# A change to a kernel

A Trainium2 kernel in Tile. Each change is traced through the code before it is run; then its result is given, and at the end why.

## The kernel

This version passes the check below. Parts that the changes do not touch are left out, as marked.

~~~python
from contextlib import ExitStack
import concourse.bass as bass
import concourse.tile as tile
from concourse import mybir
from concourse._compat import with_exitstack
from concourse.masks import make_identity
F32 = mybir.dt.float32
BF16 = mybir.dt.bfloat16
I32 = mybir.dt.int32
U16 = mybir.dt.uint16
AF = mybir.ActivationFunctionType
ALU = mybir.AluOpType
PSUM = bass.MemoryType.PSUM
DRAM = bass.MemoryType.DRAM
P = 128
EPS = 1e-5
GRP = 52
SUB = 4
RUNS = 4
RED = 8
# ... lines 21 to 39 left out
):
    nc = tc.nc
    N, D = x.shape
    H = w1aT.shape[1]
    E = src.shape[0]
    NT = E // P
# ... lines 46 to 48 left out
    RUN = NS // RUNS
    NPAD = NS - NT
    W = D + 2
    const = ctx.enter_context(tc.tile_pool(name="const", bufs=1))
    dram = ctx.enter_context(tc.tile_pool(name="dram", bufs=1, space=DRAM))
# ... lines 54 to 56 left out
    ep = by_edge.enter_context(tc.tile_pool(name="edge", bufs=1))
# ... lines 58 to 63 left out
    iota_i = const.tile([P, P], I32, name="iota_i")
    nc.gpsimd.iota(iota_i, pattern=[[1, P]], base=0, channel_multiplier=0)
    iota = const.tile([P, P], F32, name="iota")
    nc.vector.tensor_copy(iota, iota_i)
    diff_i = const.tile([P, P], I32, name="diff_i")
    nc.gpsimd.iota(diff_i, pattern=[[1, P]], base=0, channel_multiplier=-1)
    before = const.tile([P, P], F32, name="before")
    nc.vector.tensor_scalar(before, diff_i, 0.0, None, op0=ALU.is_gt)
    ones = const.tile([P, P], F32, name="ones")
# ... lines 73 to 94 left out
        nc.scalar.dma_start(t, bass.AP(tensor=ap.tensor, offset=ap.offset, ap=[[0, P], [1, ap.shape[0]]]))
# ... lines 96 to 102 left out
    ahead = 2
# ... lines 104 to 121 left out
    hi = ep.tile([P, NT], BF16, name="hi")
# ... lines 123 to 134 left out
        nc.vector.scalar_tensor_tensor(idx, a, float(NS), b, op0=ALU.mult, op1=ALU.add)
    with tc.tile_pool(name="sort", bufs=1) as sp, tc.tile_pool(name="sort_ps", bufs=1, space=PSUM) as spp:
# ... lines 137 to 143 left out
        cnt = sp.tile([P, NB], F32, name="cnt")
# ... lines 145 to 149 left out
        ps = spp.tile([P, 2, NB], F32, name="cnt_ps")
# ... lines 151 to 158 left out
        tiles = sp.tile([P, NB], F32, name="tiles")
# ... lines 160 to 168 left out
        part_f = sp.tile([P, 1], F32, name="part_f")
        nc.vector.tensor_copy(part_f, part_i)
        nc.vector.tensor_scalar(lastidx, last, part_f, None, op0=ALU.add)
        pads = sp.tile([P, NB], F32, name="pads")
        nc.vector.scalar_tensor_tensor(pads, tiles, float(P), total, op0=ALU.mult, op1=ALU.subtract)
# ... lines 174 to 201 left out
    with (
        tc.tile_pool(name="slot", bufs=2) as slp,
        tc.tile_pool(name="slot1", bufs=1) as slp1,
        tc.tile_pool(name="orow", bufs=2) as op,
        tc.tile_pool(name="ew", bufs=3) as ew,
        tc.tile_pool(name="eps", bufs=2, space=PSUM) as eps_p,
# ... lines 208 to 210 left out
        state = {"i": 0}
# ... lines 212 to 215 left out
            slot = slp1.tile([P, n], F32, name="slot", padded_shape=[P, CH * GRP])
# ... lines 217 to 243 left out
            orow = op.tile([P, GRP, W], F32, name="orow")
# ... lines 245 to 292 left out
    with (
        tc.tile_pool(name="rd", bufs=3) as rp,
        tc.tile_pool(name="rd_ps", bufs=6, space=PSUM) as rpp,
    ):
        was = None
        for t0 in range(0, RUN, RED):
            rt = rp.tile([P, RUNS, RED, W], F32, name="rt")
            nc.sync.dma_start(rt, rows_v[:, :, t0 : t0 + RED, :])
            oh = rp.tile([P, RUNS, RED, P], F32, name="oh")
# ... lines 302 to 324 left out
    with (
        tc.tile_pool(name="node1", bufs=1) as n1,
        tc.tile_pool(name="nw", bufs=3) as nw,
        tc.tile_pool(name="nw_ps", bufs=2, space=PSUM) as nps,
    ):
        for b in range(NB):
            nc.gpsimd.indirect_dma_start(
                out=agg[:, b, :],
                out_offset=None,
# ... lines 334 to 377 left out
            st = nw.tile([P, SUB, 6], F32, name="st")
# ... lines 379 to 382 left out
        nc.scalar.activation(rstd, mv[:, :, 1], AF.Sqrt, bias=eps)
        nc.vector.reciprocal(rstd, rstd)
        for b in range(NB):
            nc.vector.tensor_scalar(
                y[:, b, :], y[:, b, :], mv[:, b, 0:1], rstd[:, b : b + 1], op0=ALU.subtract, op1=ALU.mult
            )
        nc.sync.dma_start(out[: NF * P].rearrange("(b p) f -> p b f", p=P), y[:, :NF, :])
        nc.sync.dma_start(out[NF * P :], y[:REM, NF, :])
# ... lines 391 to 408 stand in the diff
EARLY = 14
# ... lines 410 to 417 stand in the diff
@with_exitstack
def fast_path(
    ctx: ExitStack,
    tc: tile.TileContext,
# ... lines 422 to 440 left out
):
    nc = tc.nc
    D, N = xT.shape
    H = w1aT.shape[1]
    NT = srcT.shape[1]
    E = NT * P
    NB = N // P + 1
    NGR = NT // NG
    REM = N - (NB - 1) * P
    NE = len(EPOCHS)
    W = H + 2
# ... lines 452 to 458 stand in the diff
    class Epoch:
        pass
    class Step:
# ... lines 462 to 472 stand in the diff
    def low_of(b, n, first=0):
        _, mean, dev = edges_of(b, n, first)
        return max(0, int(mean - dev)) // P
# ... lines 476 to 482 stand in the diff
        return max(0, int(mean - dev)) * QUAD // P
    def own_of(b, nodes, k, lo, hi_):
        g = order[k]
        return max(
            0, min((g + hi_ / BLK) * N / NGR, b * P + nodes) - max((g + lo / BLK) * N / NGR, b * P)
        )
    epochs, at_blk = [], 0
    for e, n in enumerate(EPOCHS):
        ep_ = Epoch()
        ep_.first, ep_.end = at_blk, at_blk + n
        at_blk += n
        blks = range(ep_.first, ep_.end)
# ... lines 495 to 501 stand in the diff
        ep_.low = by_bin(low_of(0, n, ep_.first), low_of(NB - 1, n, ep_.first))
        ep_.steps, lo = [], by_bin(0, 0)
        for t in FULL if e == 0 else ():
            at = next(k for k in range(n) if low_of(0, k) >= t)
            hi_ = by_bin(t, low_of(NB - 1, at))
            ep_.steps.append(Step(ep_, at, lo, hi_))
            lo = hi_
        assert all(a <= b for a, b in zip(lo, ep_.low))
        ep_.steps.append(Step(ep_, ep_.end, lo, ep_.cap))
        epochs.append(ep_)
    steps = [st for ep_ in epochs for st in ep_.steps]
    qep = Epoch()
    qep.first, qep.end = JOIN_FROM, JOIN_TO
# ... lines 515 to 521 stand in the diff
    qep.steps, lo = [], by_bin(0, 0)
    for t in FULLQ:
        at = next(k for k in range(qep.end + 1) if quads_low(0, k) >= t)
        hi_ = by_bin(t, quads_low(NB - 1, at))
        qep.steps.append(Step(qep, at, lo, hi_))
        lo = hi_
    assert all(a <= b for a, b in zip(lo, qep.low))
# ... lines 529 to 535 stand in the diff
    PADT = max(c - l for ep_ in epochs[:BUFS] for c, l in zip(ep_.cap, ep_.low))
    PADT = max(PADT, max(c - l for c, l in zip(qep.cap, qep.low)))
    STRIDE = max(epochs[0].cap) * P
    for e, ep_ in enumerate(epochs[BUFS:]):
        assert all(a >= b for a, b in zip(epochs[e % BUFS].cap, ep_.cap))
    const = ctx.enter_context(tc.tile_pool(name="fconst", bufs=1))
    dram = ctx.enter_context(tc.tile_pool(name="fdram", bufs=1, space=DRAM))
    buffers = [dram.tile([NB * STRIDE, W], F32, name=f"rows{i}") for i in range(BUFS)]
    for e, ep_ in enumerate(epochs):
        ep_.rows = buffers[e % BUFS]
    qep.rows = dram.tile([(NQ + NREST) * QUAD, W], F32, name="quads")
# ... lines 547 to 549 left out
    ep = by_edge.enter_context(tc.tile_pool(name="fedge", bufs=1))
    base_i = const.tile([1, NGR], I32, name="base_i")
    nc.sync.dma_start(base_i, first.rearrange("(o g) -> o g", o=1))
    rt_all = ep.tile([P, READS, RD * W], F32, name="rt")
    rts = [rt_all[:, i, :].rearrange("p (t f) -> p t f", f=W) for i in range(READS)]
    def lent(i, n):
        return rt_all.rearrange("p i f -> p (i f)")[:, i : i + n]
# ... lines 557 to 568 left out
    w1x_t = const.tile([D + 1, H], F32, name="w1x_t")
# ... lines 570 to 572 left out
    mvs = const.tile([P, MV, H], F32, name="mv")
    nc.scalar.dma_start(mvs[:D], w1aT[D:, None, :].to_broadcast([D, MV, H]))
    mv = [mvs[:, i, :] for i in range(MV)]
# ... lines 576 to 586 stand in the diff
    part_i = const.tile([P, 1], I32, name="part_i")
    nc.gpsimd.iota(part_i, pattern=[[0, 1]], base=0, channel_multiplier=1)
    part_f = const.tile([P, 1], F32, name="part_f")
    nc.vector.tensor_copy(part_f, part_i)
    nc.gpsimd.memset(near[: D + 1], 1.0)
    for e, ep_ in enumerate(epochs):
        ep_.tot = const.tile([P, 2 * HALF], F32, name=f"tot{e}")
    win_i = const.tile([1, NGR], I32, name="win_i")
    nc.vector.tensor_scalar(win_i, base_i, float(N - WIN), None, op0=ALU.min)
    hi = ep.tile([P, NT], BF16, name="hi")
    lo = ep.tile([P, NT], BF16, name="lo")
    rowidx = ep.tile([P, RING * NG], I32, name="rowidx")
    def bins(c0, c1):
# ... lines 600 to 612 left out
    with (
        tc.tile_pool(name="orow", bufs=1) as op,
        tc.tile_pool(name="oh", bufs=3) as ohp,
        tc.tile_pool(name="node", bufs=4) as nodep,
        tc.tile_pool(name="cps", bufs=1, space=PSUM) as cpp,
        tc.tile_pool(name="slotp", bufs=1, space=PSUM) as slpp,
        tc.tile_pool(name="sps", bufs=2, space=PSUM) as spp,
        tc.tile_pool(name="hps", bufs=3, space=PSUM) as hp,
    ):
        by_slot = ctx.enter_context(ExitStack())
# ... lines 623 to 629 stand in the diff
        ]
        join_oh = shared[:, QROWS * QUAD * W :][:, : JOIN * QUAD * P].rearrange("p (t q) -> p t q", t=JOIN)
        for r in orows:
            nc.gpsimd.memset(r[:, :, H], 1.0)
        rhss = [rp.tile([P, NG * P], F32, name=f"rhs{i}") for i in range(EDGES)]
        def edges(g):
            nc.sync.dma_start(rhss[g % EDGES][:D, :], edgeT[:, g * NG * P : (g + 1) * NG * P])
        dst_i = lent(2 * NT, NG * P)[:NGR].bitcast(I32)
        rel = lent(2 * NT + NG * P, NG * P // 2)[:NGR].bitcast(BF16)
# ... lines 639 to 657 left out
        def y_rows(b_lo, b_hi):
            for b0 in range(b_lo, b_hi, SUB):
                n = min(SUB, b_hi - b0)
                ps = hp.tile([P, SUB, H], F32, name="h_ps")
                for j in range(n):
                    b = b0 + j
                    nc.tensor.matmul(
                        ps[:, j, :], zT[: D + 1, b * P : (b + 1) * P], w1x_t, start=True, stop=True
                    )
                nc.scalar.copy(part[:, b0 : b0 + n, :H], ps[:, :n, :])
                if b0 + n == NB or (b0 + n) % (4 * SUB) == 0:
                    c0 = b0 // (4 * SUB) * (4 * SUB)
                    nc.scalar.dma_start(yv[:, c0 : b0 + n, :], part[:, c0 : b0 + n, :H])
# ... lines 671 to 693 stand in the diff
        nc.vector.scalar_tensor_tensor(
            before_w, diff_i, 0.0, eye_b, op0=ALU.is_gt, op1=ALU.add
        )
        state = {"rt": 0, "bad": 3}
# ... lines 698 to 705 stand in the diff
        none_b = const.tile([P, 2 * HALF], BF16, name="none_b")
        nc.vector.memset(none_b, 0.0)
        NBAD = 14 + 5 * NE + 2 * len(FULL) + 2 * len(FULLQ)
        bad = const.tile([P, NBAD], F32, name="bad")
        nc.vector.memset(bad, 0.0)
# ... lines 711 to 720 stand in the diff
                    quad_ramp[:, g, :], ramp, float(QUAD), BIG + g, op0=ALU.mult, op1=ALU.add
                )
# ... lines 723 to 734 stand in the diff
            )
            nc.vector.tensor_scalar(t, t, float(QUAD * NQ), None, op0=ALU.add)
        places = {}
        def place(lo, hi_):
            if (lo, hi_) not in places:
                places[lo, hi_] = const.tile([P, hi_ - lo], F32, name=f"place{lo}_{hi_}")
                for t0, n in tiles_of(lo, hi_):
                    at = slp.tile([P, 1], F32, name="at")
# ... lines 743 to 759 left out
        def wrong(tot, tiles, sign, pool):
            for b0, b1 in ((0, NB - 1), (NB - 1, NB)):
                if tiles[b0] > 0:
                    over = pool.tile([P, NB], F32, name="over")
                    nc.vector.tensor_scalar(
                        over[:, b0:b1], tot[:, b0:b1], float(tiles[b0] * P), None, op0=sign, op1=ALU.add,
                        accum_out=bad[:, state["bad"] :][:, :1],
                    )
                    state["bad"] += 1
        def tiles_of(lo, hi_):
            t0 = lo
            while t0 < hi_:
                n = -(-(hi_ - t0) // -(-(hi_ - t0) // RD))
                yield t0, n
                t0 += n
        hads = {}
# ... lines 776 to 827 stand in the diff
                v = ps[:, i, : HALF * t].rearrange("p (b t) -> p b t", t=t)
# ... lines 829 to 834 stand in the diff
            c0 = k * BLK
            at = (k - ep_.first) % SEG * BLK
            if at == 0:
                m = min(ep_.end - k, SEG) * BLK
                state["bin"] = slp1.tile([P, SEG * BLK], F32, name="bin_at")[:, :m]
# ... lines 840 to 846 stand in the diff
            nc.vector.tensor_reduce(
                row, v[:, :, :, :n].rearrange("p i b t -> p t i b"), axis=mybir.AxisListType.XY, op=ALU.max
            )
            def by_now(t):
                nc.vector.tensor_copy(t.rearrange("p (i b) -> p i b", i=2), v[:, :, :, n])
            nc.vector.scalar_tensor_tensor(
                rowidx[:, k % RING * BLK + j0 : (k % RING + 1) * BLK], row, BIG + STRIDE - 1,
                state["bin"][:, at + j0 : at + BLK], op0=ALU.min, op1=ALU.add,
# ... lines 855 to 865 left out
            if k + 1 == ep_.end:
                by_now(ep_.tot)
                unused(ep_)
                if (ep_.end - ep_.first) * BLK > 255:
                    most = slp.tile([P, 2 * HALF], F32, name="most")
                    nc.vector.tensor_scalar(
                        most, hads[k][:, :, n], 255.5, None, op0=ALU.is_gt, op1=ALU.add,
                        accum_out=bad[:, state["bad"] :][:, :1],
                    )
# ... lines 875 to 903 stand in the diff
                wrong(now, qep.low, ALU.is_gt, slp)
            for st in qep.steps[:-1]:
                if k + 1 == st.at:
                    now = slp1.tile([P, 2 * HALF], F32, name="full")
                    quads_now(now)
                    wrong(now, st.hi, ALU.is_lt, slp)
            if k + 1 == qep.end:
                quads_now(qtot)
                over = slp.tile([P, 1], F32, name="over_q")
                nc.vector.tensor_scalar(
                    over, most_q, float(QUAD * P), None, op0=ALU.is_gt, op1=ALU.add,
                    accum_out=bad[:, state["bad"] :][:, :1],
# ... lines 916 to 954 stand in the diff
                all_of = dst[g * NG * P : (g + 1) * NG * P].rearrange("(o e) -> o e", o=1)
                s = nc.sync.dma_start(rhs[D:, :].bitcast(I32), all_of.to_broadcast([WIN, NG * P]))
                edges(g)
                with tc.issue_after(s.ins):
                    w = nc.sync.value_load(win_i[0:1, g : g + 1], min_val=0, max_val=N - WIN)
                nc.sync.dma_start(near[:D, g, :], xT[:, bass.ds(w, WIN)])
                return rhs, None, mv[g % MV]
            edges(g)
            half = NG * P // 2
            rel = rhs[D:, :].bitcast(BF16).rearrange("p (h e) -> p h e", h=2)[:, :, half:]
            s = nc.sync.dma_start(
                rel, relt[g : g + 1, :].rearrange("o (h e) -> o h e", h=2).to_broadcast([WIN, 2, half])
            )
            with tc.issue_after(s.ins):
                w = nc.sync.value_load(win_i[0:1, g : g + 1], min_val=0, max_val=N - WIN)
# ... lines 970 to 977 stand in the diff
                    op=ALU.is_equal,
                )
                return
            nc.vector.tensor_tensor(
                rhs[D:, :].rearrange("p (h e) -> p h e", h=2), rel,
                in_win[D:, :, None].to_broadcast([WIN, 2, NG * P // 2]), op=ALU.is_equal,
            )
        def window(g):
            ps = hp.tile([P, H], F32, name="h_ps")
# ... lines 987 to 990 left out
        def hidden(k, parts):
            orow = orows[k % ROWS]
            rhs, _, m = made[k]
            for k0, n in parts:
                ps = hp.tile([P, SUB, H], F32, name="h_ps")
                for j in range(n):
                    c = k0 + j
                    done[k, c] = nc.tensor.matmul(
                        ps[:, j, :], rhs[:, c * P : (c + 1) * P], m, start=True, stop=True
                    ).ins.name
                nc.scalar.activation(orow[:, k0 : k0 + n, :H], ps[:, :n, :], AF.Relu)
# ... lines 1002 to 1032 stand in the diff
                    out=ep_.rows,
                    out_offset=bass.IndirectOffsetOnAxis(
                        ap=rowidx[:, k % RING * BLK + j : k % RING * BLK + j + 1], axis=0
                    ),
                    in_=orow[:, j, :W],
                    in_offset=None,
                )
                tc.declare_no_dep(s.ins, group=f"slots{e}", reason="each slot is written once")
# ... lines 1041 to 1043 left out
                later = (min(k + LEAD, NGR - 1), pace.get(j))
                if later in done:
                    tc.add_manual_dep(
                        s.ins, done[later],
                        mybir.DependencyInfo(mybir.DependencyClass.Sync, mybir.DependencyReason.DATA),
                        reason="first-layer rows are kept ahead of the scatters",
# ... lines 1050 to 1055 left out
                if k == EARLY and j == 0:
                    for c in cleared:
                        tc.add_manual_dep(
                            s.ins, c.name,
                            mybir.DependencyInfo(mybir.DependencyClass.Sync, mybir.DependencyReason.DATA),
                            reason="edges may have these slots",
                        )
        cleared, qcleared, scattered = [], [], {}
# ... lines 1064 to 1083 left out
        def read(k, st, b0, nb, t0, n):
            rt = rts[state["rt"] % READS][:, : nb * n, :]
            state["rt"] += 1
            v = rows_of(st.epoch)[b0 : b0 + nb, t0 * P : (t0 + n) * P, :]
            s = nc.sync.dma_start(
                rt.rearrange("p (b t) f -> p b (t f)", b=nb), v.rearrange("b (p t) f -> p b (t f)", p=P)
            )
            if st is not st.epoch.steps[-1]:
                for j in range(st.at, k + 1):
# ... lines 1093 to 1099 stand in the diff
                tc.add_manual_dep(
                    s.ins, scattered[t],
                    mybir.DependencyInfo(mybir.DependencyClass.Sync, mybir.DependencyReason.DATA),
                    reason="edges that may have these slots",
                )
            return rt
        def nodes_of(st, reads):
            ep_ = st.epoch
            res, at_tile = ohp.tile([P, TILES, P], F32, name="oh"), 0
            for b0, nb, t0, n, rt in reads:
                node = rt[:, :, H + 1]
                if ep_.masked and st is ep_.steps[-1] and t0 + n > ep_.low[b0]:
                    rest = int(b0 == NB - 1)
                    at = (0 if rest else b0 * (st.hi[b0] - st.lo[b0])) + t0 - st.lo[b0]
# ... lines 1114 to 1125 left out
        def summed(st, reads, oh, of_bin, bins=None):
# ... lines 1127 to 1149 left out
        def groups_of(st):
            res, bins_, tiles = [], 0, 0
            for b, nb, t0, n in reads_of(st):
                c = nb * (st.hi[b] - st.lo[b])
                if t0 == st.lo[b]:
                    if not res or bins_ + nb > SUMS or tiles + c > TILES:
                        res.append([])
                        bins_, tiles = 0, 0
                    bins_, tiles = bins_ + nb, tiles + c
# ... lines 1159 to 1179 left out
        def sum_first():
# ... lines 1181 to 1183 left out
            g.ps = spp.tile([P, SUMS, H + 1], F32, name="sum_ps")
# ... lines 1185 to 1198 left out
        epoch_of = [ep_ for ep_ in epochs for _ in range(ep_.end - ep_.first)]
# ... lines 1200 to 1232 left out
        in_order = ctx.enter_context(ExitStack())
        in_order.enter_context(
            tc.manual_schedule(
                engines={
                    mybir.EngineType.PE, mybir.EngineType.Activation, mybir.EngineType.DVE, mybir.EngineType.SP
                }
            )
        )
# ... lines 1241 to 1247 stand in the diff
            if k + 3 < NGR:
                made[k + 3] = group(k + 3)
            due = len(issued) + len(marked) + len(to_issue)
# ... lines 1251 to 1269 stand in the diff
                window(k + 2)
            if k == NEAR - 6:
                load_x()
                load_dst()
            if k + 2 < NGR:
                columns(k + 2)
                ahead = bins_of(k + 2)
            if joined(k - 1):
# ... lines 1278 to 1312 left out
            if 0 <= k - PRE < -(-NB // SUB):
                nodes_ahead((k - PRE) * SUB)
            if k in clears:
                clear(*clears[k])
            issue(k)
            g = sum_first() if due > 0 else None
            if k + 1 < NGR:
# ... lines 1320 to 1327 stand in the diff
                issue(k)
            if k >= LEAD:
                scatter(k - LEAD)
            for i in range(1, due):
# ... lines 1332 to 1351 left out
        with tc.tile_pool(name="nw", bufs=3) as nw:
# ... lines 1353 to 1383 left out
                    st = nw.tile([P, SUMS, 6], F32, name="st")
# ... lines 1385 to 1394 left out
                    off = nw.tile([P, SUMS], F32, name="off")
# ... lines 1396 to 1446 left out
def kernel(**inputs):
# ... lines 1448 to 1456 left out
    of = (np.asarray(order_of(src.size // (P * NG)))[:, None] * (P * NG) + np.arange(P * NG)).reshape(-1)
# ... lines 1458 to 1482 left out
    with tile.TileContext(nc) as tc:
        with tc.tile_pool(name="flag", bufs=1) as fp:
# ... lines 1485 to 1492 left out
~~~

## The check

Each version is built for the chip and then run in the instruction-level simulator with its race detector on. The run must end, and the outputs must be finite and agree with the reference within bounds. A version can fail by a data race, a semaphore race, a deadlock, NaN or inf, wrong values, a read of memory that it has not written, or a refusal by the build. The simulator fills memory that was never written with NaN and refuses most reads of bytes that still belong to an earlier tile. Tile gives a tile its slot at its first write; tiles of one tag take their slots in the order in which the code first writes them, while other ready work may be reordered; a deadlock over slots is found when the kernel is built.

## Change 1, to the kernel above

~~~diff
--- before.py
+++ after.py
@@ -391,18 +391,18 @@
 NG = 13
 WIN = 64
 STEP = 77
-EPOCHS = (104, 12, 4, 4)
+EPOCHS = (102, 14, 4, 4)
 NEAR = 8
 Y_AHEAD = 32
 HEAD = 117
-FULL = (4, 7, 10, 12, 15, 18)
+FULL = (5, 8, 10, 12, 14, 16)
 BIG = 2.0**20
 LATE = 4
 BUFS = 3
 RD = 6
 SUMS, TILES = 3, 12
 SEG = 9
-PRE = 14
+PRE = 100
 RING = 8
 ROWS, EDGES, READS = 5, 4, 9
 SPREAD = 4.8
@@ -410,8 +410,9 @@
 CLEAR = 4
 LEAD = 2
 JOIN, QUAD, QROWS = 3, 4, 3
-JOIN_FROM, JOIN_TO = 5, 104
-FULLQ = (2, 3, 5)
+JOIN_FROM, JOIN_TO = 5, 102
+TWICE_FROM, TWICE_TO, TWICE_ROWS = 8, 41, 5
+FULLQ = (4, 6, 7)
 FAR = -1000.0
 def order_of(ngr):
     return [i * STEP % ngr for i in range(ngr)]
@@ -452,7 +453,6 @@
     BLK = NG
     HALF = -(-NB // 2)
     T = BLK + 1
-    DIR = BLK - JOIN
     TJ = T + 1
     order = order_of(NGR)
     assert NT % NG == 0 and NGR == sum(EPOCHS) and HEAD % BLK == 0 and sorted(order) == list(range(NGR))
@@ -462,11 +462,17 @@
         def __init__(self, epoch, at, lo, hi):
             self.epoch, self.at, self.lo, self.hi = epoch, at, lo, hi
     def joined(k):
-        return JOIN_FROM <= k < JOIN_TO
+        if not JOIN_FROM <= k < JOIN_TO:
+            return 0
+        return 2 if TWICE_FROM <= k < TWICE_TO else 1
+    def direct(k):
+        return BLK - JOIN * joined(k)
+    join_at = [sum(joined(j) for j in range(k)) for k in range(NGR + 1)]
+    NJOIN = join_at[-1]
     def by_bin(of_bin, of_rest):
         return [of_bin] * (NB - 1) + [of_rest]
     def edges_of(b, n, first=0):
-        tiles = sum(DIR if joined(k) else BLK for k in range(first, first + n))
+        tiles = sum(direct(k) for k in range(first, first + n))
         nodes = min(N, (b + 1) * P) - b * P
         mean = tiles * P * nodes * (1 / N - 1 / E)
         return nodes, mean, SPREAD * mean**0.5
@@ -476,7 +482,7 @@
     def quads_of(b, n):
         nodes = min(N, (b + 1) * P) - b * P
         mean = JOIN * P * nodes * (1 / N - 1 / E)
-        n = sum(joined(k) for k in range(n))
+        n = join_at[n]
         return nodes, n * (mean + (QUAD - 1) / 2) / QUAD, SPREAD * (n * (mean + (QUAD * QUAD - 1) / 12)) ** 0.5 / QUAD
     def quads_low(b, n):
         _, mean, dev = quads_of(b, n)
@@ -495,7 +501,7 @@
         taken = order[ep_.first : ep_.end]
         def top_of(b):
             nodes, mean, dev = edges_of(b, n, ep_.first)
-            own = sum(own_of(b, nodes, k, JOIN if joined(k) else 0, BLK) for k in blks)
+            own = sum(own_of(b, nodes, k, JOIN * joined(k), BLK) for k in blks)
             rest = E % N if b == NB - 1 and NGR - 1 in taken else 0
             return -(-int(mean + own + rest + dev + 2 * SPREAD) // P)
         ep_.cap = by_bin(max(top_of(b) for b in range(NB - 1)), top_of(NB - 1))
@@ -515,7 +521,7 @@
     assert JOIN_TO == EPOCHS[0]
     def quads_top(b):
         nodes, mean, dev = quads_of(b, qep.end)
-        own = sum(own_of(b, nodes, k, 0, JOIN) for k in range(qep.first, qep.end))
+        own = sum(own_of(b, nodes, k, 0, JOIN * joined(k)) for k in range(qep.first, qep.end))
         return -(-int(mean + (own + 2 * SPREAD) / QUAD + dev + 1) * QUAD // P)
     qep.cap = by_bin(max(quads_top(b) for b in range(NB - 1)), quads_top(NB - 1))
     qep.low = by_bin(quads_low(0, qep.end), quads_low(NB - 1, qep.end))
@@ -529,7 +535,7 @@
     qep.steps.append(Step(qep, qep.end, lo, qep.cap))
     QSTRIDE = max(qep.cap) * P // QUAD
     NQ = NB * QSTRIDE
-    NREST = P * JOIN_TO
+    NREST = P * NJOIN
     for ep_ in epochs:
         ep_.name, ep_.masked, ep_.stride = "", True, None
     qep.name, qep.masked = "q", False
@@ -576,11 +582,12 @@
     zT = const.tile([P, NB * P], F32, name="zT")
     near = lent(2 * NT + NG * P * 3 // 2, NEAR * WIN).rearrange("p (g w) -> p g w", w=WIN)
     nc.vector.memset(zT[:D, N:], 0.0)
-    iota_i = const.tile([P, P], I32, name="iota_i")
+    spare = lent(2 * NT + NG * P * 3 // 2 + NEAR * WIN, 3 * P).rearrange("p (i q) -> p i q", i=3)
+    iota_i = spare[:, 0, :].bitcast(I32)
     nc.gpsimd.iota(iota_i, pattern=[[1, P]], base=0, channel_multiplier=0)
-    diff_i = const.tile([P, P], I32, name="diff_i")
+    diff_i = spare[:, 1, :].bitcast(I32)
     nc.gpsimd.iota(diff_i, pattern=[[1, P]], base=0, channel_multiplier=-1)
-    eye_b = const.tile([P, P], F32, name="eye_b")
+    eye_b = spare[:, 2, :]
     nc.vector.tensor_scalar(eye_b, diff_i, 0.0, BIG, op0=ALU.is_equal, op1=ALU.mult)
     ones = const.tile([P, P], F32, name="ones")
     nc.vector.memset(ones, 1.0)
@@ -623,7 +630,7 @@
         rp = by_slot.enter_context(tc.tile_pool(name="rhs", bufs=1))
         slp = by_slot.enter_context(tc.tile_pool(name="slot", bufs=2))
         slp1 = by_slot.enter_context(tc.tile_pool(name="slot1", bufs=1))
-        slm = by_slot.enter_context(tc.tile_pool(name="joinp", bufs=3))
+        slm = by_slot.enter_context(tc.tile_pool(name="joinp", bufs=4))
         orows = [op.tile([P, BLK, W + 1], F32, name=f"orow{i}") for i in range(ROWS)]
         mrows = [
             shared[:, i * QUAD * W : (i + 1) * QUAD * W].rearrange("p (r f) -> p r f", f=W) for i in range(QROWS)
@@ -671,23 +678,27 @@
         steady = cpp.tile([P, 512], F32, name="ramp")
         ramp = steady[:, :P]
         nc.vector.tensor_copy(ramp, iota_i)
+        from_win = const.tile([P, 1], F32, name="from_win")
+        nc.vector.tensor_scalar(from_win, part_f, -1.0, float(D), op0=ALU.mult, op1=ALU.add)
         in_win = steady[:, P : P + 1]
         nc.vector.tensor_scalar(in_win, part_f, float(-D), None, op0=ALU.add)
         words = steady[:, P + 2 : P + 2 + HALF * TJ]
         on = words.bitcast(BF16)
-        def starts_at(joint):
-            if joint:
+        def starts_at(joints):
+            if joints:
+                d = BLK - JOIN * joints
                 nc.vector.memset(words, 1.0 + 0x3F80 * 2.0**-23)
                 v = words.rearrange("p (b t) -> p b t", t=TJ)
-                for w in (0, TJ - 2):
-                    nc.vector.memset(v[:, :, w], 1.0)
-                for w in (DIR // 2, TJ // 2):
-                    nc.vector.memset(v.bitcast(I32)[:, :, w], 0x3F80)
+                for c in (0, d + 1, TJ, TJ + d + 1):
+                    if c % 2 == 0:
+                        nc.vector.memset(v[:, :, c // 2], 1.0)
+                    else:
+                        nc.vector.memset(v.bitcast(I32)[:, :, c // 2], 0x3F80)
             else:
                 v = words[:, : HALF * T]
                 nc.vector.memset(v, 1.0 + 0x3F80 * 2.0**-23)
                 nc.vector.memset(v.rearrange("p (b t) -> p b t", t=T // 2)[:, :, 0], 1.0)
-        starts_at(False)
+        starts_at(0)
         one_w = const.tile([P, P], BF16, name="one_w")
         nc.vector.memset(one_w, 1.0)
         before_w = const.tile([P, P], BF16, name="before_w")
@@ -698,8 +709,9 @@
         bins(0, HEAD)
         cnt = slpp.tile([P, 2, 512], F32, name="cnt_ps")
         near_f = cnt[:, 1, 448 : 448 + NEAR]
-        z_ps = steady[:, P + 2 + HALF * TJ :][:, :JOIN]
-        assert DIR % 2 == 0 and DIR + JOIN == BLK == 13
+        z_ps = steady[:, P + 2 + HALF * TJ :][:, : 2 * JOIN]
+        of_first = cnt[:, :, HALF * TJ : HALF * TJ + HALF]
+        assert T % 2 == 0 and TJ % 2 == 1
         nc.vector.tensor_scalar(
             near_f[D:, :], near_i[D:, :], float(N - WIN), in_win[D:, :], op0=ALU.min, op1=ALU.add
         )
@@ -711,10 +723,10 @@
         early = const.tile([P, 2 * HALF], F32, name="early")
         quad_ramp = const.tile([P, QUAD, P], F32, name="quad_ramp")
         cumq = const.tile([P, 2 * HALF], F32, name="cumq")
-        bases = [const.tile([P, 2 * HALF + 2], F32, name=f"bases{i}") for i in range(2)]
+        bases = const.tile([P, 2, 2 * HALF + 1], F32, name="bases")
         most_q = const.tile([P, 1], F32, name="most_q")
-        qplace = const.tile([P, JOIN_TO], F32, name="qplace")
-        qidx = const.tile([P, JOIN_TO], I32, name="qidx")
+        qplace = const.tile([P, 2], F32, name="qplace")
+        qidx = const.tile([P, NJOIN], I32, name="qidx")
         def join_consts():
             for g in range(QUAD):
                 nc.vector.tensor_scalar(
@@ -723,12 +735,10 @@
             nc.vector.tensor_scalar(
                 cumq, ramp[:, : 2 * HALF], float(QUAD * QSTRIDE), float(-QUAD * NQ), op0=ALU.mult, op1=ALU.add
             )
-            for t in bases:
-                nc.vector.memset(t, 0.0)
+            nc.vector.memset(bases, 0.0)
             nc.vector.memset(most_q, 0.0)
-            at = slp.tile([P, 1], F32, name="at")
-            nc.vector.tensor_scalar(at, part_f, float(NQ), None, op0=ALU.add)
-            nc.vector.tensor_scalar(qplace, ramp[:, :JOIN_TO], float(P), at, op0=ALU.mult, op1=ALU.add)
+            for i in range(2):
+                nc.vector.tensor_scalar(qplace[:, i : i + 1], part_f, float(NQ + i * P), None, op0=ALU.add)
         def quads_now(t):
             nc.vector.scalar_tensor_tensor(
                 t, ramp[:, : 2 * HALF], float(-QUAD * QSTRIDE), cumq, op0=ALU.mult, op1=ALU.add
@@ -776,52 +786,41 @@
         def bins_of(k):
             ep_ = epoch_of[k]
             c0 = k * BLK
-            if joined(k):
-                return bins_joined(k, ep_, c0)
-            if k == JOIN_TO:
-                starts_at(False)
-            oh = slp.tile([P, 2 * HALF * T], BF16, name="bins", padded_shape=[P, 2 * HALF * TJ])
-            had = slp.tile([P, 2 * HALF * T], BF16, name="had", padded_shape=[P, 2 * HALF * TJ])
-            by_bin = oh.rearrange("p (b t) -> p b t", t=T)
-            was = none_b if k == ep_.first else state["had"][:, :, BLK]
-            nc.vector.tensor_tensor(by_bin[:, :, 0], was, on[:, : 2 * HALF * T].rearrange("p (b t) -> p b t", t=T)[:, :, 1], op=ALU.mult)
-            nc.vector.tensor_tensor(
-                by_bin[:, :, 1:],
-                ramp[:, : 2 * HALF, None].to_broadcast([P, 2 * HALF, BLK]),
-                hi[:, None, c0 : c0 + BLK].to_broadcast([P, 2 * HALF, BLK]),
-                op=ALU.is_equal,
-            )
-            nc.vector.tensor_tensor_scan(had, on[:, : 2 * HALF * T], oh, 0.0, op0=ALU.mult, op1=ALU.add)
-            oh, had = (v.rearrange("p (b t) -> p b t", t=T) for v in (oh, had))
-            state["had"] = hads[k] = had
-            return oh, had
-        def bins_joined(k, ep_, c0):
-            oh = slp.tile([P, 2 * HALF * TJ], BF16, name="bins")
-            had = slp.tile([P, 2 * HALF * TJ], BF16, name="had")
-            by_bin = oh.rearrange("p (b t) -> p b t", t=TJ)
-            if k == JOIN_FROM:
-                starts_at(True)
-            one = on.rearrange("p (b t) -> p b t", t=TJ)[:, :, 1]
-            if joined(k - 1):
-                nc.vector.tensor_tensor(
-                    by_bin[:, :, 0 : DIR + 2 : DIR + 1], state["had"][:, :, DIR : DIR + 2],
-                    one[:, :, None].to_broadcast([P, 2 * HALF, 2]), op=ALU.mult,
-                )
-            else:
-                nc.vector.tensor_tensor(by_bin[:, :, 0], state["had"][:, :, BLK], one, op=ALU.mult)
-                nc.vector.memset(by_bin[:, :, DIR + 1], 0.0)
-            for t0, c, n in ((1, c0 + JOIN, DIR), (DIR + 2, c0, JOIN)):
+            oh = ohs.pop(k)
+            if joined(k) != joined(k - 1):
+                starts_at(joined(k))
+            t = TJ if joined(k) else T
+            had = slp.tile([P, 2 * HALF * t], BF16, name="had", padded_shape=[P, 2 * HALF * TJ])
+            by_bin = oh.rearrange("p (b t) -> p b t", t=t)
+            d = direct(k)
+            for t0, c, n in ((1, c0 + BLK - d, d), (d + 2, c0, BLK - d)):
+                if n == 0:
+                    continue
                 nc.vector.tensor_tensor(
                     by_bin[:, :, t0 : t0 + n],
                     ramp[:, : 2 * HALF, None].to_broadcast([P, 2 * HALF, n]),
                     hi[:, None, c : c + n].to_broadcast([P, 2 * HALF, n]),
                     op=ALU.is_equal,
                 )
-            nc.vector.tensor_tensor_scan(had, on, oh, 0.0, op0=ALU.mult, op1=ALU.add)
-            oh, had = (v.rearrange("p (b t) -> p b t", t=TJ) for v in (oh, had))
-            state["had"] = hads[k] = had
+            nc.vector.tensor_tensor_scan(had, on[:, : 2 * HALF * t], oh, 0.0, op0=ALU.mult, op1=ALU.add)
+            oh, had = (v.rearrange("p (b t) -> p b t", t=t) for v in (oh, had))
+            hads[k] = had
             return oh, had
-        def counts_of(oh, had):
+        ohs = {}
+        def carried(k):
+            t, d = (TJ if joined(k) else T), direct(k)
+            oh = ohs[k] = slp.tile([P, 2 * HALF * t], BF16, name="bins", padded_shape=[P, 2 * HALF * TJ])
+            by_bin = oh.rearrange("p (b t) -> p b t", t=t)
+            if k == epoch_of[k].first:
+                nc.scalar.copy(by_bin[:, :, 0], none_b)
+            elif joined(k) and joined(k - 1) == joined(k):
+                nc.scalar.copy(by_bin[:, :, 0 : d + 2 : d + 1], hads[k - 1][:, :, d : d + 2])
+                return
+            else:
+                nc.scalar.copy(by_bin[:, :, 0], hads[k - 1][:, :, direct(k - 1)])
+            if joined(k):
+                nc.scalar.copy(by_bin[:, :, d + 1], none_b)
+        def counts_of(k, oh, had):
             t = oh.shape[2]
             ps = cnt
             for i in range(2):
@@ -829,6 +828,8 @@
                 b = slice(i * HALF, (i + 1) * HALF)
                 nc.tensor.matmul(v, one_w, had[:, b, :], start=True, stop=False)
                 nc.tensor.matmul(v[:, :, : t - 1], before_w, oh[:, b, 1:], start=False, stop=True)
+                if joined(k) == 2:
+                    nc.tensor.matmul(of_first[:, i, :], one_w, had[:, b, direct(k) + 1 + JOIN], start=True, stop=True)
             return ps
         def slots(k, ps):
             ep_ = epoch_of[k]
@@ -840,7 +841,7 @@
                 nc.vector.tensor_scalar(
                     state["bin"], hi[:, c0 : c0 + m], float(STRIDE), -BIG, op0=ALU.mult, op1=ALU.add
                 )
-            t, j0 = (TJ, JOIN) if joined(k) else (T, 0)
+            t, j0 = (TJ if joined(k) else T), JOIN * joined(k)
             n = BLK - j0
             v = ps[:, :, : HALF * t].rearrange("p i (b t) -> p i b t", t=t)
             row = slp.tile([P, T], F32, name="row")[:, :n]
@@ -875,29 +876,44 @@
                     state["bad"] += 1
         offs, qtot = {}, const.tile([P, 2 * HALF], F32, name="qtot")
         def quads(k, v):
-            base = bases[k % 2]
-            of_bin = v[:, :, :, TJ - 1]
-            n_i = slp1.tile([P, 2 * HALF], I32, name="n_i")
-            nc.vector.tensor_scalar(
-                n_i.rearrange("p (i b) -> p i b", i=2), of_bin, float(QUAD - 1), None, op0=ALU.add
-            )
-            nc.vector.tensor_scalar(n_i, n_i, 512 - QUAD, None, op0=ALU.bitwise_and)
-            nc.vector.tensor_tensor_scan(
-                base[:, 1 : 2 * HALF + 1], ones[:, : 2 * HALF], n_i, 0.0, op0=ALU.mult, op1=ALU.add
-            )
-            at = slp1.tile([P, 2, HALF, JOIN], F32, name="at_q")
-            nc.vector.tensor_tensor(
-                at, v[:, :, :, DIR + 1 : DIR + 1 + JOIN],
-                base[:, : 2 * HALF].rearrange("p (i b) -> p i b", i=2)[:, :, :, None].to_broadcast([P, 2, HALF, JOIN]),
-                op=ALU.add,
-            )
-            nc.vector.tensor_reduce(z_ps, at.rearrange("p i b t -> p t i b"), axis=mybir.AxisListType.XY, op=ALU.max)
-            off = offs[k] = slm.tile([P, 2 * HALF], F32, name="off_q")
-            nc.vector.scalar_tensor_tensor(
-                off, base[:, : 2 * HALF], float(QUAD * P * k), cumq, op0=ALU.add, op1=ALU.subtract
-            )
-            nc.vector.tensor_tensor(cumq, n_i, cumq, op=ALU.add)
-            nc.vector.tensor_max(most_q, most_q, base[:, 2 * HALF : 2 * HALF + 1])
+            d, g = direct(k), joined(k)
+            of_all = v[:, :, :, TJ - 1]
+            n_i = slp1.tile([P, 2, 2, HALF], I32, name="n_i")
+            nc.vector.tensor_scalar(n_i[:, 0], of_all if g == 1 else of_first, float(QUAD - 1), None, op0=ALU.add)
+            if g == 2:
+                nc.vector.scalar_tensor_tensor(
+                    n_i[:, 1], of_all, float(2 * (QUAD - 1)), n_i[:, 0], op0=ALU.add, op1=ALU.subtract
+                )
+            n_i = n_i.rearrange("p g i b -> p g (i b)")
+            nc.vector.tensor_scalar(n_i[:, :g], n_i[:, :g], 512 - QUAD, None, op0=ALU.bitwise_and)
+            for i in range(g):
+                nc.vector.tensor_tensor_scan(
+                    bases[:, i, 1:], ones[:, : 2 * HALF], n_i[:, i], 0.0, op0=ALU.mult, op1=ALU.add
+                )
+            for i in range(g):
+                off = offs[k, i] = slm.tile([P, 2 * HALF], F32, name="off_q")
+                nc.vector.scalar_tensor_tensor(
+                    off, bases[:, i, : 2 * HALF], float(QUAD * P * (join_at[k] + i)), cumq, op0=ALU.add, op1=ALU.subtract
+                )
+                nc.vector.tensor_tensor(cumq, n_i[:, i], cumq, op=ALU.add)
+                nc.vector.tensor_max(most_q, most_q, bases[:, i, 2 * HALF :])
+            if g == 2:
+                second = slp1.tile([P, 2, HALF], F32, name="second")
+                nc.vector.tensor_tensor(
+                    second, bases[:, 1, : 2 * HALF].rearrange("p (i b) -> p i b", i=2), of_first, op=ALU.subtract
+                )
+            at = slp1.tile([P, 2, HALF, 2 * JOIN], F32, name="at_q")
+            for i in range(g):
+                of = slice(i * JOIN, (i + 1) * JOIN)
+                base = second if i else bases[:, 0, : 2 * HALF].rearrange("p (i b) -> p i b", i=2)
+                nc.vector.tensor_tensor(
+                    at[:, :, :, of], v[:, :, :, d + 1 : d + 1 + g * JOIN][:, :, :, of],
+                    base[:, :, :, None].to_broadcast([P, 2, HALF, JOIN]), op=ALU.add,
+                )
+            nc.vector.tensor_reduce(
+                z_ps[:, : g * JOIN], at[:, :, :, : g * JOIN].rearrange("p i b t -> p t i b"),
+                axis=mybir.AxisListType.XY, op=ALU.max,
+            )
             if k + 1 == EARLY:
                 now = slp1.tile([P, 2 * HALF], F32, name="full")
                 quads_now(now)
@@ -916,39 +932,52 @@
                 )
                 state["bad"] += 1
         joins = {}
-        def join_marks(k):
-            m = joins[k] = join_oh
+        def join_marks(k, i):
+            m = joins[k, i] = (
+                ohp.tile([P, TILES, P], F32, name="oh").rearrange("p t n -> p (t n)").rearrange("p (t q) -> p t q", t=JOIN)
+                if i else join_oh
+            )
             nc.vector.tensor_tensor(
                 m, quad_ramp.rearrange("p g q -> p (g q)")[:, None, :].to_broadcast([P, JOIN, QUAD * P]),
-                z_ps[:, :, None].to_broadcast([P, JOIN, QUAD * P]), op=ALU.is_equal,
-            )
-        def join(k):
-            orow, mrow, m = orows[k % ROWS], mrows[k % QROWS], joins.pop(k)
-            of = slm.tile([P, 1], F32, name="of_q")
+                z_ps[:, i * JOIN : (i + 1) * JOIN, None].to_broadcast([P, JOIN, QUAD * P]), op=ALU.is_equal,
+            )
+        def mrow_of(k, i):
+            q = join_at[k] + i
+            if not join_at[TWICE_FROM] <= q < join_at[TWICE_TO]:
+                return mrows[q % QROWS]
+            q %= QROWS + TWICE_ROWS
+            if q < QROWS:
+                return mrows[q]
+            return rt_all[:, READS - 1 - (q - QROWS), : QUAD * W].rearrange("p (r f) -> p r f", f=W)
+        def join(k, i):
+            orow, mrow, m = orows[k % ROWS], mrow_of(k, i), joins.pop((k, i))
+            of = ofs[k, i] = slm.tile([P, 1], F32, name="of_q")
             for g0 in range(0, QUAD, 2):
                 ps = hp.tile([P, 2, W + 1], F32, name="h_ps")
-                for i in range(2):
-                    w = W + 1 if g0 + i == 0 else W
+                for j in range(2):
+                    w = W + 1 if g0 + j == 0 else W
                     for t in range(JOIN):
                         nc.tensor.matmul(
-                            ps[:, i, :w], m[:, t, (g0 + i) * P : (g0 + i + 1) * P], orow[:, t, :w],
+                            ps[:, j, :w], m[:, t, (g0 + j) * P : (g0 + j + 1) * P], orow[:, i * JOIN + t, :w],
                             start=t == 0, stop=t == JOIN - 1,
                         )
                 nc.scalar.copy(mrow[:, g0 : g0 + 2, :], ps[:, :, :W])
                 if g0 == 0:
                     nc.scalar.copy(of, ps[:, 0, W:])
-            ofs[k] = of
         ofs = {}
         def join_places(k):
-            s = slm.tile([P, 1], F32, name="s_q")
+            g, q = joined(k), join_at[k]
+            s = slm.tile([P, 2], F32, name="s_q")[:, :g]
             hit = slp1.tile([P, 2 * HALF], F32, name="hit_q")
-            nc.vector.scalar_tensor_tensor(
-                hit, ramp[:, 1 : 2 * HALF + 1], ofs.pop(k), offs.pop(k), op0=ALU.is_equal, op1=ALU.mult, accum_out=s
-            )
+            for i in range(g):
+                nc.vector.scalar_tensor_tensor(
+                    hit, ramp[:, 1 : 2 * HALF + 1], ofs.pop((k, i)), offs.pop((k, i)), op0=ALU.is_equal, op1=ALU.mult,
+                    accum_out=s[:, i : i + 1],
+                )
+            nc.vector.scalar_tensor_tensor(s, s, -1.0 / QUAD, qplace[:, :g], op0=ALU.mult, op1=ALU.add)
             nc.vector.tensor_scalar(
-                s, s, -1.0 / QUAD, qplace[:, k : k + 1], op0=ALU.mult, op1=ALU.add
-            )
-            nc.vector.tensor_scalar(qidx[:, k : k + 1], s, float(NQ + NREST - 1), None, op0=ALU.min)
+                qidx[:, q : q + g], s, float(P * q), float(NQ + NREST - 1), op0=ALU.add, op1=ALU.min
+            )
         def group(g):
             rhs = rhss[g % EDGES]
             if g < NEAR:
@@ -970,8 +999,17 @@
             m = mv[g % MV]
             nc.sync.dma_start(m[D:, :], ytab[bass.ds(w, WIN), :])
             return rhs, rel, m
-        def columns(g):
+        def columns(g, part_of=0):
             rhs, rel, _ = made[g]
+            if g >= NEAR and joined(g) == 2:
+                of_win = rhs[D:, :].rearrange("p (h e) -> p h e", h=2)
+                if part_of == 0:
+                    nc.scalar.activation(of_win, rel, AF.Square, bias=from_win[D:, :])
+                else:
+                    nc.scalar.activation(rhs[D:, :], rhs[D:, :], AF.Relu, bias=ones[D:, :1], scale=-1.0)
+                return
+            if part_of:
+                return
             if g < NEAR:
                 nc.vector.tensor_tensor(
                     rhs[D:, :], rhs[D:, :].bitcast(I32), near_f[D:, g : g + 1].to_broadcast([WIN, NG * P]),
@@ -1002,31 +1040,32 @@
         def scatter(k):
             ep_ = epoch_of[k]
             e, orow = epochs.index(ep_), orows[k % ROWS]
-            j0 = JOIN if joined(k) else 0
-            if joined(k):
+            j0 = JOIN * joined(k)
+            for i in range(joined(k)):
+                q = join_at[k] + i
                 s = nc.gpsimd.indirect_dma_start(
                     out=qep.rows.rearrange("(q r) f -> q (r f)", r=QUAD),
-                    out_offset=bass.IndirectOffsetOnAxis(ap=qidx[:, k : k + 1], axis=0),
-                    in_=mrows[k % QROWS].rearrange("p r f -> p (r f)"),
+                    out_offset=bass.IndirectOffsetOnAxis(ap=qidx[:, q : q + 1], axis=0),
+                    in_=mrow_of(k, i).rearrange("p r f -> p (r f)"),
                     in_offset=None,
                 )
                 tc.declare_no_dep(s.ins, group="qslots", reason="each slot is written once")
                 tc.add_to_no_dep_group("qslots", s.ins)
                 tc.add_to_no_dep_group(f"qblock{k}", s.ins)
-                scattered["q", k] = s.ins.name
+                scattered["q", k, i] = s.ins.name
                 if k < EARLY:
                     tc.declare_no_dep(s.ins, group="qcleared", reason="no edge has these slots yet")
-                if k == EARLY:
+                if k == EARLY and i == 0:
                     for c in qcleared:
                         tc.add_manual_dep(
                             s.ins, c.name,
                             mybir.DependencyInfo(mybir.DependencyClass.Sync, mybir.DependencyReason.DATA),
                             reason="edges may have these slots",
                         )
-                for i, st in enumerate(qep.steps[:-1]):
+                for j, st in enumerate(qep.steps[:-1]):
                     if st.at <= k:
-                        tc.declare_no_dep(s.ins, group=f"qreads{i}", reason="later edges have later slots")
-            pace = {j0: 9, 7: BLK - 1}
+                        tc.declare_no_dep(s.ins, group=f"qreads{j}", reason="later edges have later slots")
+            pace = {j0: 9, 7 if j0 < 6 else 9: BLK - 1}
             for j in range(j0, BLK):
                 t = k * BLK + j
                 s = nc.gpsimd.indirect_dma_start(
@@ -1093,7 +1132,7 @@
                     tc.declare_no_dep(s.ins, group=f"{st.epoch.name}block{j}", reason="later edges have later slots")
                 tc.add_to_no_dep_group(f"{st.epoch.name}reads{st.epoch.steps.index(st)}", s.ins)
             blks = range(max(st.at - 1 - LEAD, st.epoch.first), st.at)
-            of = [t for b in blks for t in ([*range(b * BLK, (b + 1) * BLK)] if st.epoch.masked else [("q", b)])]
+            of = [t for b in blks for t in ([*range(b * BLK, (b + 1) * BLK)] if st.epoch.masked else [("q", b, 0), ("q", b, 1)])]
             for t in of:
                 if t not in scattered:
                     continue
@@ -1241,7 +1280,8 @@
         for g in range(3):
             made[g] = group(g)
         window(0)
-        counts = counts_of(*bins_of(0))
+        carried(0)
+        counts = counts_of(0, *bins_of(0))
         columns(0)
         slots(0, counts)
         for k, ep_ in enumerate(epoch_of):
@@ -1251,19 +1291,24 @@
             to_issue += groups_at[k]
             nc.scalar.copy(orows[k % ROWS][:, :, H + 1], lo[:, k * BLK : (k + 1) * BLK])
             if joined(k):
+                n = JOIN * joined(k)
                 nc.scalar.activation(
-                    orows[k % ROWS][:, :JOIN, H + 2], hi[:, k * BLK : k * BLK + JOIN], AF.Identity, bias=ones[:, :1]
-                )
-                join_marks(k)
+                    orows[k % ROWS][:, :n, H + 2], hi[:, k * BLK : k * BLK + n], AF.Identity, bias=ones[:, :1]
+                )
+            for i in range(joined(k)):
+                join_marks(k, i)
             if k == 1:
                 join_consts()
             if k == 0:
                 hidden(k, ((0, 4), (4, 3), (7, 3), (10, 3)))
                 window(1)
                 columns(1)
+                carried(1)
                 ahead = bins_of(1)
             if k + 1 < NGR:
-                counts = counts_of(*ahead)
+                counts = counts_of(k + 1, *ahead)
+            if k + 2 < NGR:
+                carried(k + 2)
             if k > 0:
                 hidden(k, ((0, 4), (4, 3), (7, 3)))
             if k + 2 < NEAR:
@@ -1320,8 +1365,12 @@
                 slots(k + 1, counts)
             if k > 0:
                 hidden(k, ((10, 3),))
-            if joined(k):
-                join(k)
+            for i in range(joined(k)):
+                join(k, i)
+                if i == 0 and k + 2 < NGR:
+                    columns(k + 2, 1)
+            if not joined(k) and k + 2 < NGR:
+                columns(k + 2, 1)
             made.pop(k)
             if g:
                 sum_rest(g)
~~~

### Trace

1. The hunks, in order.
- Constants: epochs 102/14/4/4, new FULL and FULLQ, PRE 100, JOIN_TO 102, TWICE 8..41 with 5 extra rows.
- `DIR` goes; `joined(k)` becomes 0/1/2, with `direct`, `join_at` and `NJOIN`.
- Capacity formulas (`edges_of`, `quads_of`, `own`) and `NREST`.
- `iota_i`, `diff_i`, `eye_b` move into `spare`, a part of `rt_all`.
- `joinp` bufs 3 to 4.
- `from_win`; `starts_at(joints)`.
- `z_ps` six columns; `of_first` in the cnt banks.
- `bases` one tile, `qplace` two columns, `qidx` NJOIN columns.
- `bins_of` merged; `carried` on ScalarE; extra matmuls in `counts_of`.
- `quads`, `join_marks`, `mrow_of`, `join`, `join_places` work per group.
- `columns` gets two ScalarE parts; scatter, read and the main loop follow.

2. Constants. 102+14+4+4 = 124, the old 104+12+4+4, so NGR holds, and `JOIN_TO == EPOCHS[0]`. FULL still has six entries and FULLQ three, so NBAD does not move. NJOIN = 3 (k=5..7) + 66 (8..40) + 61 (41..101) = 130. N and H are not printed. The step asserts depend on N: at N near 6000 to 6250 the 936 direct tiles give a low of 16 or more, against FULL's 16.

3. `starts_at`. Each pair of bins is TJ=15 words holding 30 bf16. 1.0 as fp32 zeroes the low half (even column), and 0x3F80 as an int zeroes the high half (odd column). For d=10, c = 0, 11, 15, 26 gives words 0, 5, 7, 13, the old set. For d=7, c = 0, 8, 15, 23 gives words 0 and 4 (low), 7 and 11 (high). The resets fall at positions 0 and d+1 of both bins. PSUM writes stay 4 bytes wide.

4. Is each `oh` position written before the scan? With t=15, d=7: `carried` fills 0 and 8, and the loop fills 1..7 and 9..14. With t=14: 0, then 1..13, and the empty second range is skipped. k=8 (1 to 2) copies `hads[7][:, :, 10]`; k=9 copies columns 7 and 8 of had 8 into 0 and 8; k=41 (2 to 1) copies column 7 and zeroes 11. k=102 is an epoch start and takes `none_b`. The carry at d+1 is always zero. No hole.

5. Tile lifetimes of bins and had, two slots each. Iteration k issues `counts_of(k + 1)`, then `carried(k + 2)`, which takes bins k's slot; its last reader was counts_of(k). `bins_of(k + 2)` takes had k's slot, whose last readers are counts_of(k) and carried(k+1), both earlier. The epoch-end read `hads[k]` in slots(k+1) touches had k+1, which is live. At start-up, carried(0), bins_of(0), counts, carried(1), bins_of(1), counts(1), carried(2) also need two. Every wait points backwards in program order, so the new ScalarE to VectorE hop forms no cycle.

6. Could the added `start=True` matmul damage the counts? The Trainium skill's PSUM page says the first matmul's flag clears bits over the bank, not data. Both matmuls of `v` are finished before `of_first[:, i, :]` starts, and nothing accumulates afterwards. Its columns start at HALF*15. The steady bank needs 130 + HALF*15 + 6 to fit 512, so HALF is at most 25, and `of_first` ends at 400 at most, below near_f's 448. It reads had column 7+1+3 = 11: the sum of joined positions 9..11, the first group.

7. `quads` for g=2. n0 = first+3; n1 = all+6-n0 = second+3; the mask 508 follows both, and a group has at most 384 edges. `v[8..10]` are ranks in group 0; `v[11..13]` hold first + rank, and `second = base1 - of_first` removes first. Each instruction has one PSUM input. `off` is taken before cumq advances, per group. For g=1, d=10 reads 11..13, and only three columns of `at` are written and reduced.

8. Index arithmetic. For a hit, the result is NQ + p + iP + Pq - base/4 - P(q+i) + cumq/4; the P terms cancel. For a miss it is NQ + p + P(q+i), inside NREST = 130P. The values are small integers and quarters of multiples of four, exact in fp32.

9. `joinp` with four slots. offs of k is made in iteration k-1. `if joined(k - 1):` precedes the place computation, whose own line is left out; taken there, offs of k is read early in k+1. Live at once: two of k and two of k+1, then k's are read before k+2's are written. Four suffice exactly.

10. Row buffers. A row made in iteration k is scattered in k+2, after that iteration's join, so six are live in the doubled range against a ring of eight. Entry: q=3,4 (k=8) take rt 8 and 7; q=8 (k=10) takes mrows[0], last q=0, scattered at 7; q=10 (k=11) takes mrows[2], from q=2, scattered at 9. Exit: q=69 (k=41) takes mrows[0], last q=64 of k=38, scattered at 40; q=70 and 71 replace q=65 and 66, scattered at 41. Clean.

11. Do those rt slots hold anything else? near and `spare` end at 2·1612+2496+512+384 = 6616 words. The old end, 6232, needs 54·(H+2) at least that large, and four H in a bank bound H by 128; H=128 gives 7020. near's last use is window(7) at k=5, before k=8. The printed uses of iota_i, diff_i and eye_b are all setup; left-out uses cannot be checked.
Could a read take rt 4..8 before a row there is scattered? `groups_at` is left out. At N near 6100 the first step falls at about k=37, and rts are used from 0 upward while rows last use rt 4 at k=38 and rt 8 and 7 at k=40, scattered at 42. With LATE=4, a first read near 41 would stay clear, but this rests on unseen lines. A read overlapping there would give wrong rows.

12. The second marks use an ohp tile: 12·128 = 1536 = 3·512, so the shape fits. It is taken only for k<41, mostly before sum groups hold slots, and join(k, 1) frees it in the same iteration.

13. ScalarE columns. Square(rel + D - p) is 0 on a match and at least 1 otherwise; Relu(1 - s) gives 1 or 0. In place: element e writes word e of its half and reads word 416+e/2, never behind the write for e up to 831. Part 1 for g=8 comes at k=6 after join(6, 0), before hidden(8). Both biases start at partition D like their data.

14. Scatter. Pace keys {6, 9} exist in `done` after hidden. The read's list `("q", b, 0), ("q", b, 1)` matches the new keys, and absent ones are skipped. The `spare` move frees 1536 bytes, more than the small tiles add, so space is not a concern.

15. Weighing: every printed access closes. The riskiest new access is the merged rows in rt 4..8; entry and exit close by `q %= QROWS + TWICE_ROWS` with scatter at k+2, while the first read's iteration is unseen. The forecast is a pass, with wrong values as the residual risk.

Verdict before the run: it passes the check (chance of passing: 79 in 100).

### Result

The version passed the check. It also gave the right result on a Trainium2 chip.

## Why change 1 passed

A near version deadlocked:

~~~text
DeadlockException: Deadlock detected!
Tile off_q_1234 (needed by I-1235, InstTensorScalarPtr from kernel.py::895) is waiting for a slot of tag 'off_q' (without tag= or offset=, a tile's tag is its name) of pool 'joinp' (bufs=3); all of that tag's slots are held by off_q_1097, off_q_1101, off_q_1230.
If the tiles on a line above must be live at the same time, raise bufs= for their tag or give some of them another tag.
  line 1532, in kernel: with tile.TileContext(nc) as tc:
~~~

From that version to this one:

~~~diff
--- before.py
+++ after.py
@@ -631,5 +631,5 @@
         slp = by_slot.enter_context(tc.tile_pool(name="slot", bufs=2))
         slp1 = by_slot.enter_context(tc.tile_pool(name="slot1", bufs=1))
-        slm = by_slot.enter_context(tc.tile_pool(name="joinp", bufs=3))
+        slm = by_slot.enter_context(tc.tile_pool(name="joinp", bufs=4))
         orows = [op.tile([P, BLK, W + 1], F32, name=f"orow{i}") for i in range(ROWS)]
         mrows = [
@@ -899,15 +899,15 @@
                 nc.vector.tensor_max(most_q, most_q, bases[:, i, 2 * HALF :])
             if g == 2:
-                b1 = bases[:, 1, : 2 * HALF].rearrange("p (i b) -> p i b", i=2)
-                nc.vector.tensor_tensor(b1, b1, of_first, op=ALU.subtract)
+                second = slp1.tile([P, 2, HALF], F32, name="second")
+                nc.vector.tensor_tensor(
+                    second, bases[:, 1, : 2 * HALF].rearrange("p (i b) -> p i b", i=2), of_first, op=ALU.subtract
+                )
             at = slp1.tile([P, 2, HALF, 2 * JOIN], F32, name="at_q")
             for i in range(g):
                 of = slice(i * JOIN, (i + 1) * JOIN)
+                base = second if i else bases[:, 0, : 2 * HALF].rearrange("p (i b) -> p i b", i=2)
                 nc.vector.tensor_tensor(
                     at[:, :, :, of], v[:, :, :, d + 1 : d + 1 + g * JOIN][:, :, :, of],
-                    bases[:, i, : 2 * HALF].rearrange("p (i b) -> p i b", i=2)[:, :, :, None].to_broadcast(
-                        [P, 2, HALF, JOIN]
-                    ),
-                    op=ALU.add,
+                    base[:, :, :, None].to_broadcast([P, 2, HALF, JOIN]), op=ALU.add,
                 )
             nc.vector.tensor_reduce(
~~~

Most fragile is the `off_q` ring. In the doubled range `quads(k + 1, …)` writes two `off_q` tiles, while the two of k are still held until `join_places`, which pops `offs` under `if joined(k - 1):` one iteration later. Four are live, and `tc.tile_pool(name="joinp", bufs=4)` gives four slots. The rule is in the message: tiles of a tag that must be live together need as many `bufs`.

The near version had `bufs=3`. `off_q_1234` waited while `off_q_1097`, `off_q_1101` and `off_q_1230` held all slots: likely both tiles of k=8 and the first of k=9. VectorE order is fixed by `tc.manual_schedule`, so the releasing read could not move ahead. The old single tile per block needed two.

The other differing lines cure a second fault, hidden by the deadlock. There `b1` was reduced in place by `of_first`, column 0 included. The scan writes only `bases[:, i, 1:]`, so column 0 would keep minus the first group's count of bin 0, sink further with each doubled block, and spoil the next doubled block's bin-0 `off` and places (not run). Writing to `second` leaves the zero from `nc.vector.memset(bases, 0.0)` intact. That rule comes from the code.

The trace in hindsight. The forecast was right. Step 9 decided it: two tiles of k and two of k+1, "Four suffice exactly"; the near version's message confirms that three do not. It inferred the place of `join_places` from a guard, its own line being left out.

Step 14 is false in "Pace keys {6, 9} exist in `done`": the keys are scatter columns; the values looked up in `done` are 9 and 12.

Step 7 covers `second` but does not name what keeps column 0 of `bases` at zero. Steps 11 and 12 rested on left-out lines (`groups_at`, when sum groups hold slots). The passing runs leave no fault shown there for this input.

To carry over. When a block begins to make two tiles of one tag instead of one, count those live between the write and the read an iteration later against `bufs`. When a scan writes only from column 1, check that nothing else overwrites column 0.
